# A change to a kernel

A Trainium2 kernel in raw Bass. Each change is traced through the code before it is run; then its result is given, and at the end why.

## The inputs

From the reference program:

~~~python
kernel_name = 'mk_gnn_ffn_d2_gnn_r8_2711c7'
~~~

The reference program's inputs, by name, type and shape:

~~~text
x: float32 [12500, 256]
src: int32 [212500]
dst: int32 [212500]
L0_gnn_W: float32 [256, 256]
L0_gnn_att_src: float32 [4, 64]
L0_gnn_att_dst: float32 [4, 64]
L0_gnn_bias: float32 [256]
L0_ffn_Wr: float32 [256, 8]
L0_ffn_br: float32 [8]
L0_ffn_W1: float32 [8, 256, 256]
L0_ffn_b1: float32 [8, 256]
L0_ffn_g1: float32 [8, 256]
L0_ffn_be1: float32 [8, 256]
L0_ffn_m1: float32 [8, 256]
L0_ffn_v1: float32 [8, 256]
L0_ffn_W2: float32 [8, 256, 256]
L0_ffn_b2: float32 [8, 256]
L0_ffn_g2: float32 [8, 256]
L0_ffn_be2: float32 [8, 256]
L0_ffn_m2: float32 [8, 256]
L0_ffn_v2: float32 [8, 256]
L0_ffn_Wo: float32 [8, 256, 256]
L0_ffn_bo: float32 [8, 256]
L1_gnn_W: float32 [256, 256]
L1_gnn_att_src: float32 [8, 32]
L1_gnn_att_dst: float32 [8, 32]
L1_gnn_bias: float32 [256]
L1_gnn_gamma: float32 [256]
L1_gnn_beta: float32 [256]
L1_ffn_W_gat: float32 [256, 16]
L1_ffn_att_src: float32 [4, 4]
L1_ffn_att_dst: float32 [4, 4]
L1_ffn_b_gat: float32 [16]
L1_ffn_ln_gamma: float32 [16]
L1_ffn_ln_beta: float32 [16]
L1_ffn_W1: float32 [4, 256, 512]
L1_ffn_b1: float32 [4, 512]
L1_ffn_W2: float32 [4, 512, 256]
L1_ffn_b2: float32 [4, 256]
L1_ffn_edge_index: int32 [2, 131072]
~~~

## The kernel

This version passes the check below. Parts that the changes do not touch are left out, as marked.

~~~python
from contextlib import ExitStack
import concourse.bass as bass
from concourse import mybir
ALU = mybir.AluOpType
ACT = mybir.ActivationFunctionType
AX = mybir.AxisListType
F32 = mybir.dt.float32
I32 = mybir.dt.int32
P = 128
NODES, DIM = 12500, 256
NB = -(-NODES // P)
CHUNK = 4
NCH = -(-NB // CHUNK)
ROWS = NCH * CHUNK * P
LAST = NB - (NCH - 1) * CHUNK
KC = DIM // P
# ... lines 17 to 28 left out
LOT = 4
HELD = 21
SPAN = 32
PLACED = 58
EARLY = 20
class Ctx:
# ... lines 35 to 45 left out
    def sb(self, name, shape, dt=F32):
        return self.stack.enter_context(self.nc.sbuf_tensor(f"{self.stage}_{name}", list(shape), dt))
    def ps(self, name, shape, dt=F32):
        return self.stack.enter_context(self.nc.psum_tensor(f"{self.stage}_{name}", list(shape), dt))
    def sem(self, name):
        self.sems.append(self.nc.alloc_semaphore(f"{self.stage}_{name}"))
        return self.sems[-1]
class Link:
    def __init__(self, eng, sem, base=0):
        self.eng, self.sem, self.base, self.n = eng, sem, base, 0
# ... lines 56 to 63 left out
    K = {
        "ident": c.sb("ident", [P, P]), "ones": c.sb("ones", [P, P]),
        "iota": c.sb("iota", [P, P]), "iotai": c.sb("iotai", [P, P], I32),
        "low": c.sb("low", [P, 1]), "eps": c.sb("eps", [P, 1]), "bneps": c.sb("bneps", [P, 1]),
    }
# ... lines 69 to 86 left out
def sort_keys(nc, K, name, src, dst, keys, tag, own, tables):
    M = keys[0].shape[1]
    LB, PB = M.bit_length() - 1, P.bit_length() - 1
    E = src.shape[0]
    full = E // P
    rest = E - full * P
# ... lines 93 to 228 left out
class FirstTables:
    SLOTS, LOT, STORES = 7, 8, 4
    def __init__(self, nc, K, name, xin, ws, table, copies):
        self.nc, self.K, self.name, self.ws, self.copies = nc, K, name, ws, copies
        self.xv, self.tv = (t.rearrange("(b p) d -> p b d", p=P) for t in (xin, table))
# ... lines 234 to 237 left out
    def place(self, c):
        L, C = self.LOT, self.ws.shape[2]
        self.x = [c.sb(f"x{s}", [P, 2, DIM]) for s in range(2 * L)]
        self.xn = [c.sb(f"xn{s}", [P, 2, DIM]) for s in range(L)]
        self.xT = [c.sb(f"xT{h}", [P, KC, 2, P]) for h in range(2)]
        self.rows = [c.sb(f"rows{s}", [P, 2, C]) for s in range(self.STORES)]
        self.stats = c.sb("stats", [P, 2 * L, 6])
        self.mv, self.sd, self.rstd, self.off = ([c.sb(f"{n}{h}", [P, 2 * L, w]) for h in range(2)]
                                                 for n, w in (("mv", 2), ("sd", 1), ("rstd", 1), ("off", 1)))
        self.xTp = [c.ps(f"xTp{h}", [P, KC, 2, P]) for h in range(2)]
        self.hp = [c.ps(f"hp{j}", [P, 512]) for j in range(2)]
        self.x_in = [c.sem(f"x_in{s}") for s in range(2 * L)]
        self.stored = [c.sem(f"stored{s}") for s in range(self.STORES)]
# ... lines 251 to 268 left out
    def count(self, dve, slot, half):
        nc, mv = self.nc, self.mv[slot % 2]
# ... lines 271 to 362 left out
class RouterOrder:
    SLOTS, LOCAL, SEP, PIECES, BURST = 6, 4, 32, 7, 7
    def __init__(self, nc, K, c, name, words, src, dst, sorted_keys, seps, firsts, start, count):
        self.nc, self.K, self.src, self.dst, self.start, self.count = nc, K, src, dst, start, count
        self.sorted_keys, self.seps, self.firsts = sorted_keys, seps, firsts
        self.words = sorted_keys.rearrange("(w o) -> w o", o=1)
        E = src.shape[0]
# ... lines 370 to 372 left out
        SEP = self.SEP
# ... lines 374 to 384 left out
        self.below, self.at = c.sb(f"{name}below", [P, NB]), c.sb(f"{name}at", [P, NB])
# ... lines 386 to 439 left out
    def vector(self, dve, banks):
        nc, K, keys, M = self.nc, self.K, self.keys, self.M
        tt, ts = nc.vector.tensor_tensor, nc.vector.tensor_scalar
        link = Link(dve, self.made)
# ... lines 444 to 468 left out
        link.n = 2
# ... lines 470 to 536 left out
        below, at, SEP = self.below, self.at, self.SEP
# ... lines 538 to 582 left out
class EdgeSums:
    G, LAG = 46, 3
    def __init__(self, nc, K, c, cols, H, F, table, sorted_keys, start, count, nodes, made, fill, starti, rsum, endi, has):
        self.nc, self.K, self.cols, self.H, self.table = nc, K, cols, H, table
        self.nodes, self.made = nodes, made
        self.fill, self.rsum, self.sorted_keys, self.start, self.count = fill, rsum, sorted_keys, start, count
        self.W, self.D, self.X = H + F, F // H, 2 * H + F
        self.endi, self.has, self.starti = endi, has, starti
# ... lines 591 to 624 left out
    def split_keys(self, dve):
        nc, cols, has, first, tmpn = self.nc, self.cols, self.has, self.first, self.tmpn
        dst, dstf, inner, before = self.dst, self.dstf, self.lone, self.run
        link = Link(dve, self.ready)
        ts, tt, copy = nc.vector.tensor_scalar, nc.vector.tensor_tensor, nc.vector.tensor_copy
# ... lines 630 to 650 left out
        link(nc.vector.scalar_tensor_tensor(out=tmpn[:, :], in0=self.start[:, :], scalar=-1.0,
                                            in1=self.count[:, :], op0=ALU.add, op1=ALU.add))
# ... lines 653 to 698 left out
        nc, H, W, X = self.nc, self.H, self.W, self.X
        tt, ts, scan = nc.vector.tensor_tensor, nc.vector.tensor_scalar, nc.vector.tensor_tensor_scan
        link = Link(dve, self.piece, g * (self.HIGHS + self.SUMS))
# ... lines 702 to 714 left out
        link(nc.vector.scalar_tensor_tensor(out=score, in0=score, scalar=SLOPE, in1=score, op0=ALU.mult, op1=ALU.max))
# ... lines 716 to 727 left out
        nc, H, W, D = self.nc, self.H, self.W, self.D
        link = Link(dve, self.piece, g * (self.HIGHS + self.SUMS) + self.HIGHS)
# ... lines 730 to 744 left out
        nc, K, H, W, D, X, NG = self.nc, self.K, self.H, self.W, self.D, self.X, self.NG
# ... lines 746 to 753 left out
            met, join = c.sb("met", [P, X]), c.sb("join", [P, 3, W])
# ... lines 755 to 832 left out
def edge_layout(nc, K, name, keys, cols, lay, lasts, arena, table, slot, room, landed):
    KB = cols // P
    assert keys.shape[1] == cols and KB % 4 == 0
    with Ctx(nc, name) as c:
        parts, at = [], 0
# ... lines 838 to 850 left out
        before = c.sb("before", [P, 1])
# ... lines 852 to 866 left out
        here, there, after = nodef[:, 1:cols + 1], nodef[:, 0:cols], nodef[:, 2:cols + 2]
        with nc.Block() as block:
# ... lines 869 to 934 left out
            def _(dve):
                link = Link(dve, ch)
                tt, ts, stt = nc.vector.tensor_tensor, nc.vector.tensor_scalar, nc.vector.scalar_tensor_tensor
# ... lines 938 to 1004 left out
def sum_messages(nc, K, name, tiles, H, table, lay, sums, room, beside, landed, begun=0):
    W, R, D, G, T = DIM + H, DIM + 2 * H, DIM // H, H // 4, SPAN
# ... lines 1007 to 1011 left out
    HELD = 4
    assert tiles % T == 0 and N % 2 == 1 and H % 4 == 0 and T % BANKS == 0 and LOTS % RING == 0 and LOTS % HELD == 0
    with Ctx(nc, name) as c:
# ... lines 1015 to 1024 left out
        to = [c.sb(f"to{q}", [P, LOT, P]) for q in range(RING)]
# ... lines 1026 to 1046 left out
        with nc.Block() as block:
            @block.sync
            def _(sp):
                def load_src(a, k):
                    sp.dma_start(src[a][:, :], lay["srcs"][:, bass.ds(k * T, T)]).then_inc(src_in[a], 16)
                def load_meta(a, k):
                    sp.dma_start(side[a][:, :, :], lay["side"][:, bass.ds(k * T, T), :]).then_inc(meta_in[a], 16)
# ... lines 1054 to 1090 left out
            def _(pool):
                def gather(a, u):
                    nc.gpsimd.indirect_dma_start(
                        slot[a][:, u, :], None, table,
                        bass.IndirectOffsetOnAxis(ap=src[a][:, u:u + 1], axis=0)).then_inc(landed[a], 16)
                def again(i, r):
                    pool.wait_ge(src_in[r], i * 16 + 32)
                    for q in range(LOTS):
                        pool.wait_ge(summed, i * (2 * T) + r * T + (q + 1) * LOT + RING * LOT)
                        pool.sem_inc(passed, 1)
                        for u in range(LOT):
                            gather(r, q * LOT + u)
                for a in range(2):
                    pool.wait_ge(src_in[a], 16)
                    pool.sem_inc(passed, 1)
# ... lines 1106 to 1112 left out
            def _(act):
                def rows_to(a, k, q, turn):
# ... lines 1115 to 1117 left out
                    for u in range(LOT):
                        ab = nc.scalar.activation(to[s][:, u, :], K["iota"][:, :], ACT.Abs,
                                                  bias=mark[a][:, q * LOT + u:q * LOT + u + 1])
# ... lines 1121 to 1219 left out
            def _(dve):
                tt, stt, ts = nc.vector.tensor_tensor, nc.vector.scalar_tensor_tensor, nc.vector.tensor_scalar
# ... lines 1222 to 1399 left out
class Sums:
    def __init__(self, nc, c, sums, lasts, acc):
        self.nc, self.rows, self.lasts, self.acc = nc, sums.rearrange("r (u w) -> (r u) w", u=LOT), lasts, acc
        self.arrived = [c.sem(f"sums_arrived{s}") for s in range(2)]
        self.ready = c.sem("sums_ready")
# ... lines 1405 to 1421 left out
def begin(nc, c, x, xp, arena, fill, layers):
    extra = ROWS - NODES
    copied = c.sem("x_copied")
# ... lines 1425 to 1429 left out
    with Ctx(nc, "begin") as s:
        loaded, ch = s.sem("loaded"), s.sem("ch")
        work = []
        for w, att_src, att_dst, ws, at in layers:
            F = w.shape[1]
# ... lines 1435 to 1438 left out
        with nc.Block() as block:
            @block.sync
            def _(sp):
                for w, att_src, att_dst, ws, at, F, att, prod in work:
                    sp.dma_start(ws[:, :, at:at + F], w.rearrange("(k p) f -> p k f", p=P)).then_inc(loaded, 16)
# ... lines 1444 to 1466 left out
def node_tables(nc, K, name, xin, ws, table, bias):
    N, XS, HS = NB // 2, 4, 4
    assert NB % 2 == 0
    C, TW = ws.shape[2], table.shape[1]
    with Ctx(nc, name) as c:
        x = [c.sb(f"x{s}", [P, 2, DIM]) for s in range(XS)]
        xn = [c.sb(f"xn{h}", [P, 2, DIM]) for h in range(2)]
# ... lines 1474 to 1477 left out
        stats = [c.sb(f"stats{h}", [P, 2, 6]) for h in range(2)]
        mv = [c.sb(f"mv{h}", [P, 2, 2]) for h in range(2)]
        sd = [c.sb(f"sd{h}", [P, 2, 1]) for h in range(2)]
        rstd = [c.sb(f"rstd{h}", [P, 2, 1]) for h in range(2)]
        xTp = [c.ps(f"xTp{h}", [P, KC, 2, P]) for h in range(2)]
        hp = [[c.ps(f"hp{h}{j}", [P, 512]) for j in range(2)] for h in range(2)]
        (var_ready, sd_ready, scaled, off_ready, xn_ready, xT_ready, xT_copied, h_ready, h_copied, counted, more_in,
         blank) = (
            c.sem(n) for n in ("var_ready", "sd_ready", "scaled", "off_ready", "xn_ready", "xT_ready", "xT_copied",
                               "h_ready", "h_copied", "counted", "more_in", "blank"))
        x_in = [c.sem(f"x_in{s}") for s in range(XS)]
        stored = [c.sem(f"stored{s}") for s in range(HS)]
        xv = xin.rearrange("(b p) d -> p b d", p=P)
        tv = table.rearrange("(b p) d -> p b d", p=P)
        with nc.Block() as block:
            @block.sync
            def _(sp):
                for n in range(N):
                    if n >= XS:
                        sp.wait_ge(xn_ready, n - XS + 1)
                    sp.dma_start(x[n % XS][:, :, :], xv[:, 2 * n:2 * n + 2, :]).then_inc(x_in[n % XS], 16)
                    if n == 0:
                        sp.dma_start(more[:, 0:DIM], bias.partition_broadcast(P)).then_inc(more_in, 16)
            @block.vector
            def _(dve):
                def spread(n):
# ... lines 1504 to 1506 left out
                    dve.wait_ge(x_in[n % XS], 16 * (n // XS + 1))
# ... lines 1508 to 1510 left out
                def gather(n):
# ... lines 1512 to 1515 left out
                    m.then_inc(var_ready, 1)
                def scale(n):
                    h = n % 2
                    dve.wait_ge(sd_ready, n + 1)
                    if n >= 2:
                        dve.wait_ge(xn_ready, n - 1)
                    nc.vector.reciprocal(rstd[h][:, :, :], sd[h][:, :, :]).then_inc(scaled, 1)
# ... lines 1523 to 1528 left out
                def copy_h(n):
                    if n >= HS:
                        dve.wait_ge(stored[n % HS], 16 * (n // HS))
# ... lines 1532 to 1551 left out
            def _(act):
                def root(n):
                    act.wait_ge(var_ready, n + 1)
                    nc.scalar.activation(sd[n % 2][:, :, :], mv[n % 2][:, :, 1:2], ACT.Sqrt, bias=K["eps"][:, 0:1])\
                      .then_inc(sd_ready, 1)
# ... lines 1557 to 1559 left out
                def norm(n):
# ... lines 1561 to 1563 left out
                    for j in range(2):
                        m = nc.scalar.activation(xn[n % 2][:, j, :], x[n % XS][:, j, :], ACT.Identity,
                                                 bias=off[n % 2][:, j, :], scale=rstd[n % 2][:, j, :])
                    m.then_inc(xn_ready, 1)
# ... lines 1568 to 1575 left out
            def _(pe):
                def turn(n):
                    pe.wait_ge(xn_ready, n + 1)
# ... lines 1579 to 1598 left out
            def _(pool):
                for n in range(N):
                    pool.wait_ge(h_copied, n + 1)
                    pool.dma_start(tv[:, 2 * n:2 * n + 2, :], rows[n % HS][:, :, 0:TW]).then_inc(stored[n % HS], 16)
                for s in range(HS):
                    pool.wait_ge(stored[s], 16 * len(range(s, N, HS)))
def finish_and_route(nc, K, name, acc, H, xin, xout, gamma, ws, table, keep, arena, sums, start, count, fill, starti):
    D = DIM // H
    N, R, AHEAD, LATE = NB // 2, 4, 10, 8
    C, TW = ws.shape[2], table.shape[1]
# ... lines 1609 to 1611 left out
    with Ctx(nc, name) as c:
        rden = c.sb("rden", [P, NB, H])
        begins = c.sb("begins", [P, NB])
        dest = c.sem("dest")
# ... lines 1616 to 1619 left out
        room = arena[:, arena.shape[1] - 4 * R * DIM:].rearrange("p (q s j d) -> p q s j d", q=2, s=R, j=2)
        y, u = ([room[:, q, s, :, :] for s in range(R)] for q in range(2))
        at = arena.shape[1] - 4 * R * DIM - 4 * DIM
        xn = [arena[:, at + s * 2 * DIM:at + (s + 1) * 2 * DIM].rearrange("p (j d) -> p j d", j=2) for s in range(2)]
        xT = ring("xT", [P, KC, 2, P], 2)
        stats, mv, sd, rstd, off = (ring(n, [P, 2, w]) for n, w in (
# ... lines 1626 to 1630 left out
        (par_in, inverted, divided, counted, var_ready, sd_ready, scaled, off_ready, normed, gained, done,
         counted2, var2_ready, sd2_ready, scaled2, off2_ready, xn_ready, xT_ready, xT_copied, h_ready, h_copied,
         kept, placed) = (c.sem(n) for n in (
# ... lines 1634 to 1636 left out
        x_in = [c.sem(f"x_in{s}") for s in range(R)]
        stored = [c.sem(f"stored{s}") for s in range(R)]
        blocks = lambda d: d.rearrange("(b p) d -> p b d", p=P)
        xv, ov, tv = blocks(xin), blocks(xout), blocks(table)
        heads = lambda a: a.rearrange("p b (h d) -> p b h d", h=H)
        gains = par[:, :].unsqueeze(1).to_broadcast([P, 2, DIM])
        with nc.Block() as block:
            @block.sync
            def _(sp):
                def load(n):
                    sp.dma_start(x[n % R][:, :, :], xv[:, 2 * n:2 * n + 2, :]).then_inc(x_in[n % R], 16)
                sp.dma_start(par[:, :], gamma.partition_broadcast(P)).then_inc(par_in, 16)
# ... lines 1649 to 1678 left out
            def _(act):
                def root(n):
                    act.wait_ge(var_ready, n + 1)
                    nc.scalar.activation(sd[n % R][:, :, :], mv[n % R][:, :, 1:2], ACT.Sqrt,
                                         bias=K["eps"][:, 0:1]).then_inc(sd_ready, 1)
                def norm(n):
# ... lines 1685 to 1687 left out
                    for j in range(2):
                        m = nc.scalar.activation(u[n % R][:, j, :], t[n % R][:, j, :], ACT.Identity,
                                                 bias=off[n % R][:, j, :], scale=rstd[n % R][:, j, :])
                    m.then_inc(normed, 1)
                def store(n):
                    act.wait_ge(done, n + 1)
                    act.dma_start(ov[:, 2 * n:2 * n + 2, :], y[n % R][:, :, :]).then_inc(stored[n % R], 16)
                def root2(n):
                    act.wait_ge(var2_ready, n + 1)
                    nc.scalar.activation(sd2[n % R][:, :, :], mv2[n % R][:, :, 1:2], ACT.Sqrt,
                                         bias=K["eps"][:, 0:1]).then_inc(sd2_ready, 1)
                def norm2(n):
# ... lines 1700 to 1702 left out
                    for j in range(2):
                        m = nc.scalar.activation(xn[n % 2][:, j, :], y[n % R][:, j, :], ACT.Identity,
                                                 bias=off2[n % R][:, j, :], scale=rstd2[n % R][:, j, :])
                    m.then_inc(xn_ready, 1)
# ... lines 1707 to 1718 left out
                for s in range(R):
                    act.wait_ge(stored[s], 16 * len(range(s, N, R)))
            @block.tensor
            def _(pe):
                def turn(n):
                    pe.wait_ge(xn_ready, n + 1)
# ... lines 1725 to 1746 left out
            def _(dve):
                tt, stt = nc.vector.tensor_tensor, nc.vector.scalar_tensor_tensor
# ... lines 1749 to 1764 left out
                def gather(n):
# ... lines 1766 to 1768 left out
                    m.then_inc(var_ready, 1)
                def scale(n):
                    dve.wait_ge(sd_ready, n + 1)
                    nc.vector.reciprocal(rstd[n % R][:, :, :], sd[n % R][:, :, :]).then_inc(scaled, 1)
# ... lines 1773 to 1779 left out
                def finish(n):
                    dve.wait_ge(x_in[n % R], 16 * (n // R + 1))
                    if n >= R:
                        dve.wait_ge(stored[n % R], 16 * (n // R))
                        dve.wait_ge(xn_ready, n - R + 1)
# ... lines 1785 to 1815 left out
def normalise(nc, K, dve, link, x, stats, mv, sd, rstd, xn, var_ready, sd_ready, passed, count, J):
    for j in range(J):
        m = nc.vector.bn_stats(stats[:, j, :], x[:, j, :])
    link(m)
    dve.sem_inc(passed, 1)
    for j in range(J):
        m = nc.vector.bn_aggr(mv[:, j, :], stats[:, j, :])
    m.then_inc(var_ready, 1)
    dve.wait_ge(sd_ready, count)
    link(nc.vector.reciprocal(rstd[:, 0:J, :], sd[:, 0:J, :]))
    for j in range(J):
        m = nc.vector.tensor_scalar(xn[:, j, :], x[:, j, :], mv[:, j, 0:1], rstd[:, j, :], ALU.subtract, ALU.mult)
    return m
def mixing_weights(nc, c, name, arena, wr, br, w1, b1, bn1, w2, b2, bn2, wo, bo):
    NE = w1.shape[0]
    size = NE * KC * DIM
    big = [arena[:, q * size:(q + 1) * size] for q in range(3)]
    w = {"wrs": c.sb(f"{name}wrs", [P, KC, NE]), "brs": c.sb(f"{name}brs", [P, NE]), "bos": c.sb(f"{name}bos", [P, NE, DIM]),
         "par": c.sb(f"{name}par", [P, 2, 5, NE * KC]), "w_in": c.sem(f"{name}w_in"), "big_in": [c.sem(f"{name}big_in{q}") for q in range(3)],
# ... lines 1835 to 1850 left out
def mix_experts(nc, K, name, acc, H, bias, xin, xout, beta, lifted, w, order, sums):
    wrs, brs, bos, w_in = w["wrs"], w["brs"], w["bos"], w["w_in"]
    w1s, w2s, wos = w["big"]
    NE = brs.shape[1]
    par = w["par"][:, :, :, :].rearrange("p l q (e k) -> p l q e k", k=KC)
    NT = CHUNK * P
    YPC = 2 * NE
    LINKS, XLINKS, AHEAD = 6, 6, 2
    at = lambda i, J: slice(i % HELD * CHUNK, i % HELD * CHUNK + J)
    with Ctx(nc, name) as c:
        scale, shift = c.sb("scale", [P, 2, NE, KC]), c.sb("shift", [P, 2, NE, KC])
        x, xn = (c.sb(n, [P, CHUNK, DIM]) for n in ("x", "xn"))
        par_a, rden = c.sb("bias", [P, DIM]), c.sb("rden", [P, CHUNK, H])
        par_b = c.sb("beta", [P, DIM])
# ... lines 1865 to 1867 left out
        stats, mv = c.sb("stats", [P, CHUNK, 6]), c.sb("mv", [P, CHUNK, 2])
        sd, rstd = c.sb("sd", [P, CHUNK, 1]), c.sb("rstd", [P, CHUNK, 1])
# ... lines 1870 to 1874 left out
        (par_ready, root_ready, x_in, var_ready, sd_ready, xn_ready, xT_ready, xT_copied, logits_ready,
         scores_ready, exp_ready, biased, h1_ready, h1_done, h2_ready, h2_done, y_ready,
         y_used, x_used, ysum_ready, stored, passed, ch, normalised, bias_in, raised,
         lifted_out) = (c.sem(n) for n in (
# ... lines 1879 to 1882 left out
        xv = xin.rearrange("(b p) d -> p b d", p=P)
        ov, lv = (t.rearrange("(b p) d -> p b d", p=P) for t in (xout, lifted))
        with nc.Block() as block:
            @block.sync
            def _(sp):
                sp.dma_start(x[:, :, :], xv[:, 0:CHUNK, :]).then_inc(x_in, 16)
                sp.dma_start(par_a[:, :], bias.partition_broadcast(P)).then_inc(bias_in, 16)
                sp.dma_start(par_b[:, :], beta.partition_broadcast(P)).then_inc(bias_in, 16)
                order.load(sp)
                def load(i, J=CHUNK):
                    sp.wait_ge(x_used, i + 1)
                    sp.dma_start(x[:, 0:J, :], xv[:, bass.ds(i * CHUNK + CHUNK, J), :]).then_inc(x_in, 16)
# ... lines 1895 to 1902 left out
            def _(pool):
                def store(i, J=CHUNK):
                    pool.wait_ge(ysum_ready, i + 1)
                    rows = acc[:, at(i, J), 0:DIM]
                    pool.dma_start(ov[:, bass.ds(i * CHUNK, J), :], rows).then_inc(stored, 16)
                    pool.wait_ge(stored, i * 16 + 16)
# ... lines 1909 to 1911 left out
                    pool.dma_start(lv[:, bass.ds(i * CHUNK, J), :], rows).then_inc(lifted_out, 16)
# ... lines 1913 to 1927 left out
                def outputs(i):
                    return lambda n: pool.wait_ge(y_ready, i * YPC + 2 * n + 1)
# ... lines 1930 to 1940 left out
            def _(act):
# ... lines 1942 to 1945 left out
                def root(i, J=CHUNK):
                    act.wait_ge(var_ready, i + 1)
                    nc.scalar.activation(sd[:, 0:J, :], mv[:, 0:J, 1:2], ACT.Sqrt, bias=K["eps"][:, 0:1])\
                      .then_inc(sd_ready, 1)
# ... lines 1950 to 1954 left out
                def step(i, J, later):
                    act.wait_ge(scores_ready, i + 1)
                    nc.scalar.activation(wgt[:, 0:J, :], wgt[:, 0:J, :], ACT.Exp).then_inc(exp_ready, 1)
                    for e in range(NE):
                        for l, (pp, hs, ready, done) in enumerate(((h1p, h1s, h1_ready, h1_done),
                                                                   (h2p, h2s, h2_ready, h2_done))):
                            for m in range(KC):
                                act.wait_ge(ready, i * (NE * KC) + e * KC + m + 1)
                                nc.scalar.activation(hs[e % 2][:, m, 0:J * P], pp[m][:, 0:J * P], ACT.Relu,
                                                     bias=shift[:, l, e, m:m + 1], scale=scale[:, l, e, m:m + 1])\
# ... lines 1965 to 1976 left out
            def _(pe):
                pe.wait_ge(w_in, 16 * w["loads"])
                def turn(i, J=CHUNK):
                    pe.wait_ge(xn_ready, i + 1)
# ... lines 1981 to 1993 left out
                def step(i, J, later, level=None):
                    Q = J // 2
                    def free(e, q):
                        pe.wait_ge(y_used, i * YPC + e * Q + q + (1 if Q == 2 or e == 0 else 2))
# ... lines 1998 to 2006 left out
                    for e in range(NE):
# ... lines 2008 to 2020 left out
                        for j in range(J):
# ... lines 2022 to 2026 left out
                            if j % 2:
                                mm.then_inc(y_ready, 1)
# ... lines 2029 to 2042 left out
            def _(dve):
                link = Link(dve, ch)
                dve.sem_inc(y_used, 2)
# ... lines 2046 to 2055 left out
                def normal(i, J=CHUNK):
                    link = Link(dve, normalised, i * XLINKS)
                    rows, share = acc[:, at(i, J), 0:DIM], rden[:, 0:J, :]
                    heads = lambda t: t.rearrange("p j (h d) -> p j h d", h=H)
                    dve.wait_ge(sums.ready, i + 1)
                    link(nc.vector.reciprocal(share, acc[:, at(i, J), DIM:DIM + H]))
# ... lines 2062 to 2065 left out
                    dve.wait_ge(x_in, i * 16 + 16)
                    link(nc.vector.tensor_tensor(rows, rows, x[:, 0:J, :], ALU.add))
                    dve.sem_inc(x_used, 1)
                    normalise(nc, K, dve, link, rows, stats, mv, sd, rstd, xn, var_ready, sd_ready, passed, i + 1,
                              J).then_inc(xn_ready, 1)
                    assert link.n == XLINKS
                def step(i, J, later, looped=False):
                    link = Link(dve, ch, i * LINKS + base)
                    Q = J // 2
                    w, now = wgt[:, 0:J, :], lambda n: i * YPC + n * Q + 2
                    rows = acc[:, at(i, J), 0:DIM]
# ... lines 2077 to 2086 left out
                    for e in range(NE):
                        dve.wait_ge(y_used, now(e))
# ... lines 2089 to 2094 left out
                        for q in range(Q):
                            dve.wait_ge(y_ready, i * YPC + Q * e + q + 1)
# ... lines 2097 to 2101 left out
                            m.then_inc(y_used, 1)
                            if q == 0 and 0 < e < NE - 1 and not looped:
                                next(ordering, None)
                        if e == 0 and later:
                            normal(i + 1, later)
                    dve.wait_ge(y_used, now(NE))
# ... lines 2108 to 2122 left out
def expert_weights(nc, c, name, arena, w1, b1, w2, b2):
    NE, _, HID = w1.shape
    HC = HID // P
    at, parts = 0, []
    for n in (NE * KC * HID, NE * HC * DIM, NE * DIM):
        parts.append(arena[:, at:at + n])
        at += n
    w = {"w1s": parts[0].rearrange("p (e k h) -> p e k h", e=NE, k=KC),
         "w2s": parts[1].rearrange("p (e k h) -> p e k h", e=NE, k=HC),
         "b2s": parts[2].rearrange("p (e d) -> p e d", e=NE), "b1s": c.sb(f"{name}b1s", [P, NE * HC]),
         "w_in": c.sem(f"{name}w_in"), "rest": arena[:, at:]}
# ... lines 2134 to 2138 left out
    def issue(sp):
        with nc.allow_non_contiguous_dma("features of a bias go to the partitions"):
# ... lines 2141 to 2143 left out
def expert_outputs(nc, K, name, xin, z, w, edges, room):
    w1s, w2s, b2s, w_in = w["w1s"], w["w2s"], w["b2s"], w["w_in"]
    NE, HC = w1s.shape[1], w2s.shape[2]
    NT = CHUNK * P
    b1s = w["b1s"][:, :].rearrange("p (e k) -> p e k", e=NE)
    hid = w["rest"][:, 0:2 * HC * NT].rearrange("p (q k t) -> p q k t", q=2, k=HC)
    at = 2 * HC * NT + 2 * CHUNK * DIM
    outs = w["rest"][:, 2 * HC * NT:at].rearrange("p (q j d) -> p q j d", q=2, j=CHUNK)
# ... lines 2152 to 2158 stand in the diff
        sd, rstd = c.sb("sd", [P, CHUNK, 1]), c.sb("rstd", [P, CHUNK, 1])
        hp = [c.ps(f"hp{m}", [P, NT]) for m in range(HC)]
# ... lines 2161 to 2180 stand in the diff
                          .then_inc(stored, 16)
                        sp.wait_ge(stored, i * (16 * NE) + 16 * (e + 1))
                        sp.sem_inc(z_free, 1)
                    if g is not None:
                        edges.store(sp, g, g * G, G)
                G, LAG, NG = edges.G, edges.LAG, edges.NG
                for i in range(LAG):
                    step(i, CHUNK, CHUNK)
# ... lines 2189 to 2197 left out
            def _(pool):
                assert edges.LOTS == 2 * NE and (edges.NG + 1) * edges.LOTS - 1 - edges.AHEAD <= (NCH - 1) * 2 * NE + LAST // 2 * NE
                edges.fetch(pool, y_ready)
            @block.scalar
            def _(act):
                def root(i, J=CHUNK):
                    act.wait_ge(var_ready, i + 1)
                    nc.scalar.activation(sd[:, 0:J, :], mv[:, 0:J, 1:2], ACT.Sqrt, bias=K["eps"][:, 0:1])\
                      .then_inc(sd_ready, 1)
# ... lines 2207 to 2211 left out
                def step(i, J, later, g=None):
                    for e in range(NE):
                        for m in range(HC):
                            act.wait_ge(h_ready, i * (NE * HC) + e * HC + m + 1)
                            nc.scalar.activation(hs[e % 2][:, m, 0:J * P], hp[m][:, 0:J * P], ACT.Gelu,
                                                 bias=b1s[:, e, m:m + 1])\
                              .then_inc(h_done, 1)
                        if e == 1 and later:
                            root(i + 1, later)
                        if e == 2 and g is not None:
                            edges.weigh(act, g, edges.G)
                    if later:
                        copy_xT(i + 1, later)
# ... lines 2225 to 2235 left out
            def _(pe):
                def turn(i, J=CHUNK):
                    pe.wait_ge(xn_ready, i + 1)
                    for k in range(KC):
                        for j in range(J):
                            mm = nc.tensor.transpose(tp[k][:, j, :], xn[:, j, k * P:(k + 1) * P], K["ident"][:, :])
# ... lines 2242 to 2249 left out
                def step(i, J, later):
                    Q = J // 2
                    for e in range(NE):
                        if e + 1 < NE:
                            hidden(i, e + 1, J)
                        elif later:
                            pe.wait_ge(xT_copied, (i + 1) * KC + KC)
                            hidden(i + 1, 0, later)
                        if e == NE - 2 and later:
                            turn(i + 1, later)
                        pe.wait_ge(h_done, i * (NE * HC) + (e + 2) * HC)
                        for j in range(J):
                            if j % 2 == 0:
                                pe.wait_ge(y_used, i * (2 * NE) + Q * e + j // 2 + (1 if Q == 2 or e == 0 else 2))
# ... lines 2264 to 2266 left out
                            if j % 2:
                                mm.then_inc(y_ready, 1)
# ... lines 2269 to 2274 left out
                step(NCH - 2, CHUNK, LAST)
                step(NCH - 1, LAST, 0)
            @block.vector
            def _(dve):
                dve.sem_inc(h_done, HC)
                dve.sem_inc(y_used, 2)
                dve.sem_inc(z_free, 2)
                dve.wait_ge(w_in, 16 * w["loads"])
# ... lines 2283 to 2289 stand in the diff
                def step(i, J, later, g=None, pair=None, half=0):
                    Q = J // 2
                    for e in range(NE):
                        dve.wait_ge(z_free, i * NE + e + 1)
                        for q in range(Q):
                            dve.wait_ge(y_ready, i * (2 * NE) + Q * e + q + 1)
                            nc.vector.tensor_tensor(zs[e % 2][:, 2 * q:2 * q + 2, :], yp[q][:, :, :],
# ... lines 2297 to 2302 stand in the diff
                        if e == 1 and g is not None:
                            edges.highs(dve, g, g * G, G, (edges.rows_in[half], pair * (16 * G) + 16 * G))
                        if e == 3 and g is not None:
                            edges.sums(dve, g, g * G, G)
                G, LAG, NG = edges.G, edges.LAG, edges.NG
                assert NE == 4
                normal(0)
                edges.split_keys(dve)
                for i in range(LAG):
                    step(i, CHUNK, CHUNK)
                for t in range(0, NG // 2 - 1):
                    for half in range(2):
# ... lines 2315 to 2321 stand in the diff
    REST = NODES - (NB - 1) * P
    assert NB % 2 == 0 and REST > 0 and all(a % 2 == 0 for a, _ in PARTS)
    with Ctx(nc, name) as c:
        sums = c.sb("sums", [P, NB, X])
        none = c.sb("none", [P, NB])
        gate = c.sb("gate", [P, NB, NE])
        most = max(b - a for a, b in PARTS)
        own, old, lifted, den = (c.sb(n, [P, most, H]) for n in ("own", "old", "lifted", "den"))
        agg, sq = c.sb("agg", [P, most, F]), c.sb("sq", [P, most, F])
# ... lines 2331 to 2337 stand in the diff
        zs += [c.sb(f"zs{s}", [P, 2, NE * DIM])[:, :, :] for s in range(held, XS)]
        y = [c.sb(f"y{s}", [P, 2, DIM]) for s in range(YS)]
        part0 = [c.sb(f"part0{s}", [P, 2, DIM]) for s in range(YS)]
        diag = [c.sb(f"diag{s}", [P, 2, NE - 1, P]) for s in range(DS)]
        rest = [c.ps(f"rest{s}", [P, 2, DIM]) for s in range(YS)]
        (par_in, score_ready, own_ready, var_ready, sd_ready, top_ready, exp_ready, ch, gated, spread_ready, begun, summed,
         done) = (
            c.sem(n) for n in ("par_in", "score_ready", "own_ready", "var_ready", "sd_ready", "top_ready",
                               "exp_ready", "ch", "gated", "spread_ready", "begun", "summed", "done"))
# ... lines 2347 to 2353 stand in the diff
            def _(sp):
                for q, a in enumerate((bias, gamma, beta)):
                    sp.dma_start(par[:, q, :], a.partition_broadcast(P)).then_inc(par_in, 16)
                for n in range(N):
                    s = n % XS
# ... lines 2359 to 2365 stand in the diff
                for q, (a, b) in enumerate(PARTS):
                    for u in range(a, b):
                        nc.gpsimd.indirect_dma_start(sums[:, u, :], None, rsum,
                                                     bass.IndirectOffsetOnAxis(ap=endi[:, u:u + 1], axis=0))\
                            .then_inc(sums_in[q], 16)
            @block.tensor
# ... lines 2372 to 2378 stand in the diff
                    for j in range(2):
                        for e in range(1, NE):
                            mm = nc.tensor.matmul(rest[n % YS][:, j, :], diag[n % DS][:, j, e - 1, :],
                                                  zs[s][:, j, e * DIM:(e + 1) * DIM], start=(e == 1), stop=(e == NE - 1))
                    mm.then_inc(summed, 1)
            @block.scalar
            def _(act):
                def weigh(q, n):
# ... lines 2387 to 2390 left out
                    act.wait_ge(var_ready, q + 1)
                    nc.scalar.activation(var[:, 0:n, :], var[:, 0:n, :], ACT.Sqrt, bias=K["eps"][:, 0:1])\
                      .then_inc(sd_ready, 1)
                    act.wait_ge(top_ready, q + 1)
                    nc.scalar.activation(sc[:, 0:n, :], sc[:, 0:n, :], ACT.Exp).then_inc(exp_ready, 1)
                def store(n):
                    s = n % YS
                    act.wait_ge(done, n + 1)
                    if n < N - 1:
                        act.dma_start(ov[:, 2 * n:2 * n + 2, :], y[s][:, :, :]).then_inc(stored[s], 16)
                    else:
                        act.dma_start(out[(NB - 2) * P:(NB - 1) * P, :], y[s][:, 0, :]).then_inc(stored[s], 16)
                        act.dma_start(out[(NB - 1) * P:NODES, :], y[s][0:REST, 1, :]).then_inc(stored[s], 16)
                def widen(part, n):
# ... lines 2405 to 2407 left out
                    for j in range(2):
                        for e in range(1, NE):
                            m = nc.scalar.activation(diag[n % DS][:, j, e - 1, :], K["ident"][:, :], ACT.Identity,
                                                     scale=gate[:, 2 * n + j, e:e + 1])
# ... lines 2412 to 2420 left out
                for q in range(YS):
                    act.wait_ge(stored[q], 16 * (len(range(q, N, YS)) + (q == (N - 1) % YS)))
            @block.vector
            def _(dve):
                link = Link(dve, ch)
                tt, ts, stt = nc.vector.tensor_tensor, nc.vector.tensor_scalar, nc.vector.scalar_tensor_tensor
                def choose(part, a, b):
# ... lines 2428 to 2437 left out
                    link(tt(got, got, has[:, a:b].unsqueeze(2).to_broadcast([P, n, X]), ALU.mult))
                    link(tt(high, high, none[:, a:b].unsqueeze(2).to_broadcast([P, n, H]), ALU.add))
                    link(tt(w_own, asn[:, a:b, :], adn[:, a:b, :], ALU.add))
                    link(stt(out=w_own, in0=w_own, scalar=SLOPE, in1=w_own, op0=ALU.mult, op1=ALU.max))
# ... lines 2442 to 2454 left out
                    link(tt(heads(g), heads(hn[:, a:b, :]), spread(w_own), ALU.mult))
# ... lines 2456 to 2464 left out
                    dve.sem_inc(var_ready, 1)
                    dve.wait_ge(sd_ready, part + 1)
# ... lines 2467 to 2482 left out
                    link(nc.vector.tensor_reduce(mn[:, :, 0], score, AX.X, ALU.max))
                    link(tt(score, score, wide(mn, NE), ALU.subtract))
                    dve.sem_inc(top_ready, 1)
                    dve.wait_ge(exp_ready, part + 1)
                    link(tt(score, score, beaten, ALU.mult))
                    link(nc.vector.tensor_reduce(mn[:, :, 0], score, AX.X, ALU.add))
                    link(nc.vector.reciprocal(mn, mn))
                    link(tt(gate[:, a:b, :], score, wide(mn, NE), ALU.mult))
# ... lines 2491 to 2502 stand in the diff
                        dve.wait_ge(stored[n % YS], 16 * (n // YS))
                    dve.wait_ge(begun, n + 1)
                    dve.wait_ge(summed, n + 1)
                    tt(y[n % YS][:, :, :], part0[n % YS][:, :, :], rest[n % YS][:, :, :], ALU.add).then_inc(done, 1)
                link(ts(none[:, :], has[:, :], -LOW, LOW, ALU.mult, ALU.add))
                for part, (a, b) in enumerate(PARTS):
                    choose(part, a, b)
                    for n in range(a // 2, b // 2):
# ... lines 2511 to 2515 left out
def gnn_two_layers(nc, a, out):
    def dram(name, shape, dt=F32):
        return nc.dram_tensor(name, shape, dt).ap()
    with Ctx(nc, "k") as c:
        K = make_constants(nc, c)
        xs = [dram(f"x{j}", (ROWS, DIM)) for j in range(4)]
        heads = [a[f"L{q}_gnn_att_src"].shape[0] for q in range(2)]
        H, NE = a["L1_ffn_att_src"].shape
        F = H * NE
        arena = c.sb("arena", [P, 2 * SPAN * (DIM + 2 * max(heads))])[:, :]
        sizes = [KC * (DIM + 2 * n) for n in heads]
        room = c.sb("ws", [P, sum(sizes)])[:, :]
        wide = [room[:, sum(sizes[:q]):sum(sizes[:q + 1])].rearrange("p (k f) -> p k f", k=KC) for q in range(2)]
        wide.append(c.sb("wsr", [P, KC, F + 2 * H])[:, :, :])
        fill = dram("rfill", (a["L1_ffn_edge_index"].shape[1], H))
        copies = begin(nc, c, a["x"], xs[0], arena, fill,
# ... lines 2532 to 2535 left out
        mixing, load_mixing = mixing_weights(
            nc, c, "f0", arena, a[f + "Wr"], a[f + "br"], a[f + "W1"], a[f + "b1"],
# ... lines 2538 to 2540 left out
        experts, load_experts = expert_weights(nc, c, "f1", arena, a[f + "W1"], a[f + "b1"], a[f + "W2"], a[f + "b2"])
        router = a["L1_ffn_edge_index"]
        RE = router.shape[1]
# ... lines 2544 to 2548 left out
        E = a["src"].shape[0]
# ... lines 2550 to 2559 left out
        with Ctx(nc, "g0") as g:
            words = g.sb("words", [P, 2 * slots])
            keys = [words[:, j * slots:(j + 1) * slots] for j in range(2)]
            sort_keys(nc, K, "sk", a["src"], a["dst"], keys, KEY | 1 << NODE_BITS, True,
                      FirstTables(nc, K, "g0nt", xs[0], wide[0], htab[0], copies))
# ... lines 2565 to 2567 left out
            landed = [g.sem(f"landed{j}") for j in range(2)]
            edge_layout(nc, K, "el", keys[settled(slots)], cols, lay, lasts, arena, htab[0], slot,
# ... lines 2570 to 2573 left out
            mix_experts(nc, K, "f0", acc, heads[0], a["L0_gnn_bias"], xs[0], xs[2], a["L1_gnn_beta"], xs[1],
                        mixing, order, Sums(nc, g, sums[0], lasts, acc))
        C = F + 2 * H
        table = dram("rtab", (NB * P, C))
        made = arena[:, NE * a["L1_ffn_W1"].shape[2] * (KC + DIM // P) + NE * DIM:][:, 0:NB * C]\
            .rearrange("p (b w) -> p b w", w=C)
        with Ctx(nc, "g1") as g:
            node_tables(nc, K, "g1nt", xs[2], wide[1], htab[1], a["L1_gnn_bias"])
            acc = g.sb("acc", [P, HELD * CHUNK, DIM + heads[1]])
            sum_messages(nc, K, "g1sm", tiles, heads[1], htab[1], lay, sums[1],
                         acc[:, :, :].rearrange("p b w -> p (b w)"), load_experts,
                         [g.sem(f"landed{a}") for a in range(2)])
            finish_and_route(nc, K, "g1fa", acc, heads[1], xs[1], xs[3], a["L1_gnn_gamma"], wide[2],
                             table, made, arena, Sums(nc, g, sums[1], lasts, acc), rstart, rcount, fill, starti)
        with Ctx(nc, "r") as r:
            f = "L1_ffn_"
            z = dram("z", (ROWS, NE * DIM))
            nodes = r.sb("nodes", [P, NB, C])[:, :, :]
            asn, hn, adn = nodes[:, :, 0:H], nodes[:, :, H:H + F], nodes[:, :, H + F:C]
            endi, has = r.sb("endi", [P, NB], I32)[:, :], r.sb("has", [P, NB])[:, :]
            rsum = dram("rsum", (RE, C))
            with Ctx(nc, "re") as e:
                edges = EdgeSums(nc, K, e, rcols, H, F, table, rsorted, rstart, rcount, nodes, made, fill,
                                 starti, rsum, endi, has)
# ... lines 2598 to 2604 stand in the diff
        'L1_gnn_att_dst', 'L1_gnn_bias', 'L1_gnn_gamma', 'L1_gnn_beta', 'L1_ffn_W_gat', 'L1_ffn_att_src',
        'L1_ffn_att_dst', 'L1_ffn_b_gat', 'L1_ffn_ln_gamma', 'L1_ffn_ln_beta', 'L1_ffn_W1', 'L1_ffn_b1', 'L1_ffn_W2',
        'L1_ffn_b2', 'L1_ffn_edge_index']
def kernel(**inputs):
    import numpy as _np
    import concourse.bacc as _bacc
    from concourse import mybir as _mybir
    from concourse.bass_utils import run_bass_kernel_spmd as _run
    nc = _bacc.Bacc("TRN2", target_bir_lowering=False, num_devices=1)
# ... lines 2614 to 2623 left out
~~~

## The check

Each version is built for the chip and then run in the instruction-level simulator with its race detector on. The run must end, and the outputs must be finite and agree with the reference within bounds. A version can fail by a data race, a semaphore race, a deadlock, NaN or inf, wrong values, a read of memory that it has not written, or a refusal by the build. The simulator fills memory that was never written with NaN and refuses most reads of bytes that still belong to an earlier tile. The race detector takes semaphore waits and drains, with what follows from them, as order. Queue order serves between TensorE's matmuls and transposes, except in the row-tile case below; on another engine it does not order a compute instruction's write after an earlier compute instruction's read, whatever the distance. It also counts as data races, when nothing orders them, two engines on one PSUM bank and 32-partition quadrant, reads included; two matmuls from different row tiles of one tiling mode into one bank and quadrant; and two Pool instructions in which different Q7 cores both read or both write the same 16 partitions, the cores being counted from each operand's start partition. A wait on an engine's compute instruction covers its earlier compute instructions. Most reads of SBUF or PSUM bytes last written under another tensor's name are refused, padding included.

## Change 1, to the kernel above

~~~diff
--- before.py
+++ after.py
@@ -2152,7 +2152,8 @@
     xT = w["rest"][:, at:at + KC * NT].rearrange("p (k t) -> p k t", k=KC)
     LINKS = 2
     with Ctx(nc, name) as c:
-        x, xn = room[:, 0:CHUNK * DIM].rearrange("p (j d) -> p j d", j=CHUNK), c.sb("xn", [P, CHUNK, DIM])
+        xs, xn = (room[:, 0:CHUNK * DIM].rearrange("p (j d) -> p j d", j=CHUNK), w["rest"][:, at + KC * NT:at + KC * NT + CHUNK * DIM].rearrange("p (j d) -> p j d", j=CHUNK)),\
+            c.sb("xn", [P, CHUNK, DIM])
         zs = [outs[:, j, :, :] for j in range(2)]
         hs = [hid[:, j, :, :] for j in range(2)]
         stats, mv = c.sb("stats", [P, CHUNK, 6]), c.sb("mv", [P, CHUNK, 2])
@@ -2161,20 +2162,22 @@
         yp = [c.ps(f"yp{m}", [P, 2, DIM]) for m in range(2)]
         tp = [c.ps(f"tp{m}", [P, CHUNK, P]) for m in range(2)]
         names = ("x_in", "var_ready", "sd_ready", "xn_ready", "xT_ready", "xT_copied", "h_ready", "h_done",
-                 "y_ready", "y_used", "z_ready", "z_free", "stored", "passed", "ch")
+                 "y_ready", "y_used", "z_ready", "z_free", "stored", "passed", "ch", "joined")
         (x_in, var_ready, sd_ready, xn_ready, xT_ready, xT_copied, h_ready, h_done, y_ready, y_used, z_ready,
-         z_free, stored, passed, ch) = (c.sem(n) for n in names)
+         z_free, stored, passed, ch, joined) = (c.sem(n) for n in names)
         xv = xin.rearrange("(b p) d -> p b d", p=P)
         zv = z.rearrange("(b p) f -> p b f", p=P)
         with nc.Block() as block:
             @block.sync
             def _(sp):
-                sp.dma_start(x[:, :, :], xv[:, 0:CHUNK, :]).then_inc(x_in, 16)
+                sp.dma_start(xs[0], xv[:, 0:CHUNK, :]).then_inc(x_in, 16)
                 edges.load_keys(sp)
                 def step(i, J, later, g=None):
                     if later:
                         sp.wait_ge(xn_ready, i + 1)
-                        sp.dma_start(x[:, 0:later, :], xv[:, bass.ds(i * CHUNK + CHUNK, later), :]).then_inc(x_in, 16)
+                        if i:
+                            sp.wait_ge(joined, i * NE)
+                        sp.dma_start(xs[(i + 1) % 2][:, 0:later, :], xv[:, bass.ds(i * CHUNK + CHUNK, later), :]).then_inc(x_in, 16)
                     for e in range(NE):
                         sp.wait_ge(z_ready, i * NE + e + 1)
                         sp.dma_start(zv[:, bass.ds(i * CHUNK, J), e * DIM:(e + 1) * DIM], zs[e % 2][:, 0:J, :])\
@@ -2283,7 +2286,7 @@
                 def normal(i, J=CHUNK):
                     link = Link(dve, ch, i * LINKS)
                     dve.wait_ge(x_in, i * 16 + 16)
-                    normalise(nc, K, dve, link, x, stats, mv, sd, rstd, xn, var_ready, sd_ready, passed, i + 1,
+                    normalise(nc, K, dve, link, xs[i % 2], stats, mv, sd, rstd, xn, var_ready, sd_ready, passed, i + 1,
                               J)\
                         .then_inc(xn_ready, 1)
                     assert link.n == LINKS
@@ -2297,6 +2300,9 @@
                                                     b2s[:, e, :].unsqueeze(1).to_broadcast([P, 2, DIM]), ALU.add)\
                               .then_inc(y_used, 1)
                         dve.wait_ge(y_used, i * (2 * NE) + Q * (e + 1) + 2)
+                        nc.vector.tensor_tensor(zs[e % 2][:, 0:J, :], zs[e % 2][:, 0:J, :], xs[i % 2][:, 0:J, :], ALU.add)\
+                            .then_inc(joined, 1)
+                        dve.wait_ge(joined, i * NE + e + 1)
                         dve.sem_inc(z_ready, 1)
                         if e == 0 and later:
                             normal(i + 1, later)
@@ -2315,7 +2321,7 @@
                         step(t * 2 + (LAG + half), CHUNK, CHUNK, t * 2 + half, t, half)
                 step(NCH - 2, CHUNK, LAST, NG - 2, NG // 2 - 1, 0)
                 step(NCH - 1, LAST, 0, NG - 1, NG // 2 - 1, 1)
-def choose_and_sum(nc, K, name, rsum, endi, has, H, NE, asn, adn, hn, bias, gamma, beta, xin, z, out, arena):
+def choose_and_sum(nc, K, name, rsum, endi, has, H, NE, asn, adn, hn, bias, gamma, beta, z, out, arena):
     F, X = H * NE, 2 * H + H * NE
     PARTS = ((0, 8), (8, 24), (24, 56), (56, NB))
     N, XS, YS, DS, LATE = NB // 2, 12, 4, 2, 2
@@ -2331,7 +2337,6 @@
         mean, var = c.sb("mean", [P, most, 1]), c.sb("var", [P, most, 1])
         par = c.sb("par", [P, 3, F])
         sc, beat, one = (c.sb(n, [P, most, NE]) for n in ("sc", "beat", "one"))
-        x = [c.sb(f"x{s}", [P, 2, DIM]) for s in range(XS)]
         held = arena.shape[1] // (2 * NE * DIM)
         zs = [arena[:, s * 2 * NE * DIM:(s + 1) * 2 * NE * DIM].rearrange("p (j f) -> p j f", j=2)
               for s in range(min(held, XS))]
@@ -2347,7 +2352,7 @@
         sums_in = [c.sem(f"sums_in{q}") for q in range(len(PARTS))]
         x_in = [c.sem(f"x_in{s}") for s in range(XS)]
         stored = [c.sem(f"stored{s}") for s in range(YS)]
-        xv, zv = xin.rearrange("(b p) d -> p b d", p=P), z.rearrange("(b p) f -> p b f", p=P)
+        zv = z.rearrange("(b p) f -> p b f", p=P)
         ov = out[0:(NB - 2) * P, :].rearrange("(b p) d -> p b d", p=P)
         with nc.Block() as block:
             @block.sync
@@ -2359,7 +2364,6 @@
                     if n >= XS:
                         sp.wait_ge(begun, n - XS + 1)
                         sp.wait_ge(summed, n - XS + 1)
-                    sp.dma_start(x[s][:, :, :], xv[:, 2 * n:2 * n + 2, :]).then_inc(x_in[s], 16)
                     sp.dma_start(zs[s], zv[:, 2 * n:2 * n + 2, :]).then_inc(x_in[s], 16)
             @block.gpsimd
             def _(pool):
@@ -2372,7 +2376,7 @@
             def _(pe):
                 for n in range(N):
                     s = n % XS
-                    pe.wait_ge(x_in[s], 32 * (n // XS + 1))
+                    pe.wait_ge(x_in[s], 16 * (n // XS + 1))
                     pe.wait_ge(spread_ready, n + 1)
                     if n >= YS:
                         pe.wait_ge(done, n - YS + 1)
@@ -2491,12 +2495,11 @@
                     dve.sem_inc(gated, 1)
                 def begin(n):
                     s = n % XS
-                    dve.wait_ge(x_in[s], 32 * (n // XS + 1))
+                    dve.wait_ge(x_in[s], 16 * (n // XS + 1))
                     if n >= YS:
                         dve.wait_ge(done, n - YS + 1)
                     for j in range(2):
-                        m = stt(out=part0[n % YS][:, j, :], in0=zs[s][:, j, 0:DIM], scalar=gate[:, 2 * n + j, 0:1],
-                                in1=x[s][:, j, :], op0=ALU.mult, op1=ALU.add)
+                        m = ts(part0[n % YS][:, j, :], zs[s][:, j, 0:DIM], gate[:, 2 * n + j, 0:1], None, ALU.mult)
                     m.then_inc(begun, 1)
                 def add(n):
                     if n >= YS:
@@ -2598,7 +2601,7 @@
                 expert_outputs(nc, K, "f1", xs[3], z, experts, edges, room)
                 edges.finish()
             choose_and_sum(nc, K, "cs", rsum, endi, has, H, NE, asn, adn, hn, a[f + "b_gat"], a[f + "ln_gamma"],
-                           a[f + "ln_beta"], xs[3], z, out, arena)
+                           a[f + "ln_beta"], z, out, arena)
 _INS = ['x', 'src', 'dst', 'L0_gnn_W', 'L0_gnn_att_src', 'L0_gnn_att_dst', 'L0_gnn_bias', 'L0_ffn_Wr', 'L0_ffn_br',
         'L0_ffn_W1', 'L0_ffn_b1', 'L0_ffn_g1', 'L0_ffn_be1', 'L0_ffn_m1', 'L0_ffn_v1', 'L0_ffn_W2', 'L0_ffn_b2',
         'L0_ffn_g2', 'L0_ffn_be2', 'L0_ffn_m2', 'L0_ffn_v2', 'L0_ffn_Wo', 'L0_ffn_bo', 'L1_gnn_W', 'L1_gnn_att_src',
~~~

### Trace

1. The hunks in order.
 - `expert_outputs`: `x` becomes `xs`, two buffers: `room[:, 0:1024]` and `w["rest"][:, at + KC * NT : + CHUNK * DIM]`.
 - New semaphore `joined`, in names and unpacking.
 - SP: the first load goes to `xs[0]`; later loads go to `xs[(i + 1) % 2]`, with `joined >= i * NE` when `i` is nonzero.
 - DVE `normal`: reads `xs[i % 2]`.
 - DVE `step`: a new in-place add of `xs[i % 2]` into `zs[e % 2]`, incrementing `joined`, waited before `z_ready`.
 - `choose_and_sum`: loses parameter `xin`, the `x` tiles, `xv` and the x load; the two `x_in` waits fall from 32 to 16 per round.
 - `begin`: `stt` becomes `ts(..., gate, None, ALU.mult)`.
 - The call site drops `xs[3]`.

2. Constants. NB = ceil(12500/128) = 98, NCH = 25, LAST = 98 - 96 = 2, ROWS = 12800, NE = 4 by the assert, KC = 2, NT = 512, CHUNK * DIM = 1024. The steps run i = 0..2, then t * 2 + 3 + half, then 23 and 24, so NG = 22.

3. Does `xs[1]` fit in `rest`? The arena has 64 * (256 + 2 * maxheads) words. The weights take 4*2*HID + 4*HC*256 + 1024. `at` = 2*HC*512 + 2048, xT takes 1024 and `xs[1]` the next 1024. PSUM holds HC banks of `hp`, two of `yp` and two of `tp`, so HC is at most 4. With HC = 4 the weights are 9216 and the use of `rest` ends at 4096 + 2048 + 1024 + 1024 = 8192; the arena must then hold 17408 words, which is exactly maxheads = 8. With maxheads = 4 it is 16896, and the slice would run past the end of `rest`. With HC = 2 the weights are 5120, the use ends at 6144, and any head count fits. `H % 4 == 0` and `G = H // 4` permit 4 and 8, and `max(heads)` allows the layers to differ. The fit is possible to the word.

4. Does another live view share `xs[1]`? `made` begins at offset 9216 of the arena for HID = 512, which is the start of `rest`, where `hid` already lies. `finish_and_route` keeps its ring in the last 4096 + 1024 words, clear of `made` (98 * C words). Under HC = 4 and 8 heads that ring starts at 12288, so `made` ends at or below `rest` word 3072, below 7168 where `xs[1]` starts. `outs` ends at 6144 and xT at 7168. No live overlap appears. The name is `arena` throughout, and the DMA writes the bytes before the first read.

5. Is the load into `xs[(i + 1) % 2]` ordered after the readers of that buffer? It replaces chunk i - 1. Its readers are `bn_stats` and `tensor_scalar` in `normal(i - 1)`, and the four adds of step i - 1. `xn_ready >= i + 1` covers the first. `joined >= 4 * i` covers the adds: each step gives four increments, one per e, also for the short chunk. At i = 1 the wait is 4, the adds of step 0. At i = 12 it is 48. At i = 23 it is 92; `later` = 2 loads two blocks into `xs[0]`. At i = 24 there is no load. At i = 0 `xs[1]` has no reader yet in this block. This order holds.

6. Can the add read x too early or after overwriting? `normal(i)` already waited `x_in >= 16 * i + 16` on DVE. During step i the load is of i + 1, into the other buffer; load i + 2 needs `joined` 4 * (i + 1). Loads are one at a time in `x_in`: load i + 2 needs `xn_ready` i + 2, after DVE consumed load i + 1. The counter cannot be met by mixed increments.

7. Does the in-place add race with the bias adds? DVE waits `y_used >= i * 8 + Q * (e + 1) + 2`. The initial 2 plus Q per expert gives exactly that value after both bias adds. For i = 24, Q = 1, e = 3: 192 + 4 + 2, equal to the total. The Trainium skill warns that the VectorE drain does not make a same-engine read after write safe; this wait on the completed writes does. The same holds on the output side: `dve.wait_ge(joined, i * NE + e + 1)` stands before `sem_inc(z_ready, 1)`, so the SP store sees finished bytes. The next write to this `zs` slot, two experts later, waits `z_free >= i * 4 + e + 1`: with initial 2, that means the store of expert e - 2 has landed. This also orders the write after the add.

8. Is the added instruction legal? Both inputs are SBUF fp32 starting at partition 0, the same quadrant, so the two-input quadrant hazard in the Trainium skill does not arise. Shapes are [128, J, 256] on all operands. Equal in-place addresses stream element by element, and two-source fp32 has no 2-port mode.

9. Deadlock? SP in step i waits `joined` 4 * i, but its own step i - 1 already waited `z_ready` 4 * i, which DVE raises after the same `joined` value. The wait adds no new edge. PE depends on `y_used`, incremented before the add. No cycle arises.

10. Is `i` an ordinary integer for `if i` and `% 2`? DVE's loop is `for t in range(0, NG // 2 - 1)`, plain Python. SP's middle loop is left out; the printed SP lines do not suggest a runtime index.

11. `choose_and_sum` counts: each slot s receives one DMA of 16 per round. PE and DVE both wait `16 * (n // 12 + 1)`: n = 0 gives 16, n = 48 gives 80, slot 0's fifth round. Slot reuse still waits `begun` and `summed`. No printed line still uses `x`, `xv` or `xin`.

12. `ts` with scalar2 None and op0 mult: the scalar is a [P, 1] fp32 slice of `gate`, legal as a pointer scalar for VectorE. Output `part0` keeps its `done` wait, and `begun` still rides the second j.

13. Values: before, the sum was g0*z0 + x + Σ g_e*z_e. Now it is Σ g_e*(z_e + x). Printed lines multiply score by `beaten`, reduce with add, take the reciprocal and multiply, so the gates sum to 1 within rounding. Padding rows were read before as well and only 12500 are stored. z is written for all 98 blocks. The result agrees to fp32 rounding.

14. Weighing: synchronisation and values close. The riskiest new access is the load into `xs[1]`, closed for order by `sp.wait_ge(joined, i * NE)`. What stays open is whether `rest` reaches 1024 words past xT, which would be a build refusal. The forecast is a pass with that reservation.

Verdict before the run: it passes the check (chance of passing: 77 in 100).

### Result

The version passed the check.

## Why change 1 passed

A near version failed with a semaphore race:

~~~text
SemaphoreRace: DVE (I-82862) waits for semaphore $122 f1_x_in >= 16, which can be met by SP (I-74603) (incremented it to 16) and also by SP (I-74606) (incremented it to 32): on hardware the wait may pass after either.
~~~

From that version to this one:

~~~diff
--- before.py
+++ after.py
@@ -2175,4 +2175,5 @@
                 def step(i, J, later, g=None):
                     if later:
+                        sp.wait_ge(xn_ready, i + 1)
                         if i:
                             sp.wait_ge(joined, i * NE)
~~~

Double buffering invites dropping the SP's `sp.wait_ge(xn_ready, i + 1)`, since `xs[1]` is free while `xs[0]` is still being read. That line also keeps the two loads apart on their shared semaphore `x_in`.

The near version lacks exactly this line. At i = 0 `if i` skips the `joined` wait, so SP issues load 0 into `xs[0]` and load 1 into `xs[1]` with no printed wait between them (the body of `edges.load_keys` is left out). `normal(0)` waits `x_in >= 16`, and the message names two SP increments that can meet it, to 16 and to 32. Load 0 takes `x_in` to 16 and load 1 takes it to 32, so these are the two loads.

With the line, load 1 waits `xn_ready >= 1`, raised only after `normalise` followed the `x_in` wait. For i >= 1 the order would already follow: `joined >= 4 * i` comes after `normal(i)`, called at e == 0 of step i - 1.

The message states the rule. The Trainium skill's DMA page adds the hardware reason: engine completions of a second DMA in flight can fill the count before the first has landed. What the near version does on a chip was not run.

Buffer reuse is held too: `joined >= i * NE` follows all four adds of step i - 1.

The trace in hindsight. The forecast was right. Step 6 decided it: load i + 2 "needs `xn_ready` i + 2, after DVE consumed load i + 1", which is the line the near version lacks. Step 14 ranks the `joined` wait as the closing line, while step 9 had shown that it adds no new edge, because SP had already waited `z_ready` 4 * i; the near run points to `xn_ready` instead. Step 3's open doubt, whether `rest` reaches past xT, is settled for this build and these shapes. Step 10 rested on left-out SP lines, and step 3 did not take HID and the head counts from the input shapes.

To carry over. When a load is double-buffered but its DMAs still count on one semaphore, check on the first trip that some wait orders the second DMA after the increment of the first or after the consumer's wait on the first; a free buffer alone does not do that.
